# A change to a kernel

A Trainium2 kernel in raw Bass. Each change is traced through the code before it is run; then its result is given, and at the end why.

## The inputs

From the reference program:

~~~python
kernel_name = 'mk_decoder_preln_d2_seqx_r8_6da7cf'
~~~

The reference program's inputs, by name, type and shape:

~~~text
x: float32 [16, 128, 128]
ctx_1024: float32 [16, 128, 128]
L0_attn_mask: bool [256, 256]
L0_attn_Wq: float32 [128, 128]
L0_attn_Wk: float32 [128, 128]
L0_attn_Wv: float32 [128, 128]
L0_attn_Wout: float32 [128, 128]
L0_xattn_w_out: float32 [128, 128]
L0_xattn_b_out: float32 [128]
L0_ffn_W_exp: float32 [128, 512]
L0_ffn_b_exp: float32 [512]
L0_ffn_up_weights: float32 [9, 256, 2, 2]
L0_ffn_up_bias: float32 [512]
L0_ffn_down_weights: float32 [9, 256, 2, 2]
L0_ffn_W_con: float32 [512, 128]
L0_ffn_b_con: float32 [128]
L0_ffn_down_bias: float32 [128]
L1_attn_W_Q: float32 [512, 128]
L1_attn_W_K: float32 [512, 128]
L1_attn_W_V: float32 [512, 128]
L1_attn_W_g_w: float32 [512, 128]
L1_attn_W_g_b: float32 [512]
L1_attn_W_O: float32 [128, 512]
L1_attn_decay_log: float32 [8]
L1_xattn_Wq: float32 [128, 128]
L1_xattn_bq: float32 [128]
L1_xattn_Wk: float32 [128, 128]
L1_xattn_bk: float32 [128]
L1_xattn_Wv: float32 [128, 128]
L1_xattn_bv: float32 [128]
L1_xattn_Wo: float32 [128, 128]
L1_xattn_bo: float32 [128]
L1_ffn_Wr: float32 [128, 8]
L1_ffn_br: float32 [8]
L1_ffn_W1: float32 [8, 128, 512]
L1_ffn_b1: float32 [8, 512]
L1_ffn_W2: float32 [8, 512, 128]
L1_ffn_b2: float32 [8, 128]
~~~

## The kernel

This version passes the check below. Parts that the changes do not touch are left out, as marked.

~~~python
import numpy as np
from contextlib import ExitStack
import concourse.bass as bass
from concourse import mybir
FP32 = mybir.dt.float32
BF16 = mybir.dt.bfloat16
I32 = mybir.dt.int32
U32 = mybir.dt.uint32
ALU = mybir.AluOpType
ACT = mybir.ActivationFunctionType
AX = mybir.AxisListType
B = 16
T = 128
D = 128
EPS = 1e-5
G, J = 4, 4
DH = D // (G * J)
EARLY, LATE = slice(0, 12), slice(12, B)
class Core:
    def __init__(self, nc, ctx):
        self.nc, self.ctx = nc, ctx
# ... lines 22 to 24 left out
        self.rstd = self.sb("rstd", [T, B, 1])
        self.dev = self.sb("dev", [T, B])
        self.var = self.sb("var", [T, B])
# ... lines 28 to 31 left out
        self.ones = self.sb("ones", [128, 128])
# ... lines 33 to 35 left out
        self.bank = [ctx.enter_context(nc.psum_tensor(f"bank{i}", [128, 512], FP32)) for i in range(8)]
        self.layer_sems = []
    def sb(self, name, shape, dt=FP32):
        return self.ctx.enter_context(self.nc.sbuf_tensor(name, shape, dt))
# ... lines 40 to 54 left out
def variance(core, dve, seqs, s_var, n=0):
    st, mean, dev, var = core.stats[:, seqs, :], core.mean[:, seqs, 0], core.dev[:, seqs], core.var[:, seqs]
# ... lines 57 to 65 left out
def inverse_deviation(core, pool, seqs, s_var, s_rstd, n=0):
# ... lines 67 to 74 left out
class AttnMem:
    def __init__(self, core, part):
        def sb(name, shape, dt=FP32):
            return part.enter_context(core.nc.sbuf_tensor(name, shape, dt))
# ... lines 79 to 94 left out
        self.wq, self.wk, self.wv = (sb(f"at_{w}", [D, D]) for w in ("wq", "wk", "wv"))
        self.ctx = sb("at_ctx", [T, B, D])
        self.bias = sb("at_bias", [T, D])
Q = 4
K_SLOTS = 3
GROUPS = B // Q
V = 2 * B
LO, HI = 5, 4
def spin(core, pe, bank, n):
    for _ in range(n):
        pe.matmul(bank[:, 0:128], core.ident_b[:, :], core.ident_b[:, :], start=True, stop=True)
# ... lines 106 to 133 left out
def attention(core, m, f, lin, a, sems, then):
# ... lines 135 to 139 left out
     col_made, biased, up_done, gelu_done, down_done, ff_done, ff_stat) = sems.at
# ... lines 141 to 145 left out
    scale = float(DH) ** -0.5
    SELF, CROSS = range(GROUPS), range(GROUPS, 2 * GROUPS)
# ... lines 148 to 185 left out
        for dst, src in ((lin.gap, "c_gap"), (lin.tri, "c_tri"), (lin.gate_bias, "gate_bias_col")):
# ... lines 187 to 202 left out
        for dst, src in ((lin.wq, "lin_WqT"), (lin.wk, "lin_WkT"), (lin.wv, "lin_WvT"), (lin.wg, "lin_WgT")):
# ... lines 204 to 225 left out
    def gpsimd(pool):
        def inverse(vg):
            seqs = slice(Q * (vg % GROUPS), Q * (vg % GROUPS) + Q)
            pool.wait_ge(varied, 6 * (vg + 1))
            pool.tensor_tensor(core.var[:, seqs], core.var[:, seqs], core.eps[:, seqs], ALU.add).then_inc(rstd, 1)
            pool.wait_ge(rstd, 3 * vg + 1)
            pool.tensor_tensor(core.rstd[:, seqs, 0], core.var[:, seqs], core.neg_half[:, seqs], ALU.pow)\
                .then_inc(rstd, 1)
            pool.wait_ge(rstd, 3 * vg + 2)
            pool.tensor_tensor(m.shift[:, seqs], m.neg_mean[:, seqs], core.rstd[:, seqs, 0], ALU.mult)\
                .then_inc(rstd, 1)
# ... lines 237 to 243 left out
        def residual(g):
            seqs = slice(Q * (g % GROUPS), Q * (g % GROUPS) + Q)
# ... lines 246 to 249 left out
        def values(g):
            seqs = slice(Q * (g - GROUPS), Q * (g - GROUPS) + Q)
# ... lines 252 to 255 left out
        def fold(step):
# ... lines 257 to 268 left out
            else:
                pool.wait_ge(folded, step)
                dst, one, two = fold_views(row, f.part, forward=not down)
                pool.tensor_tensor(dst, one, two, ALU.add).then_inc(folded, 1)
        def fold_bias(stage):
            row, w, n = (f.bias_lo, f.w_lo, stage) if stage < LO else (f.bias_hi, f.w_hi, stage - LO)
            part = f.part_lo if stage < LO else f.part_hi
# ... lines 276 to 282 left out
            dst, one, two = fold_views(row, part, forward=True)
# ... lines 284 to 340 left out
    def scalar(act):
        def normalise(s):
# ... lines 343 to 347 left out
            act.activation(m.n[:, g % 2, s % Q, :], core.x[:, b, :], ACT.Identity,
                           bias=m.shift[:, b:b + 1], scale=core.rstd[:, b, :]).then_inc(normed, 1)
        def copy_round(r):
# ... lines 351 to 363 left out
            else:
                if kind == "k" and g >= 2:
                    act.wait_ge(k_made, Q * (g - 1))
                dst = m.kT if kind == "k" else m.q
# ... lines 368 to 375 left out
        def copy_mix(i):
            cols = slice(0 if i - 1 < V else 2, 3 if i >= 2 else 2)
# ... lines 378 to 429 left out
    def vector(dve):
        def vary(vg):
            seqs = slice(Q * (vg % GROUPS), Q * (vg % GROUPS) + Q)
            st, dev, var = core.stats[:, seqs, :], core.dev[:, seqs], core.var[:, seqs]
# ... lines 434 to 493 left out
        ones = m.v[:, :, :, :, :].rearrange("p s b h w -> p (s b h w)")\
# ... lines 495 to 731 left out
class FoldMem:
    def __init__(self, core, part):
        sb = core.sb
        def sb_part(name, shape):
            return part.enter_context(core.nc.sbuf_tensor(name, shape, FP32))
# ... lines 737 to 743 left out
        self.part = sb_part("fo_part", [D, 2, H3])
# ... lines 745 to 761 left out
class LinMem:
    def __init__(self, core):
        sb = core.sb
        self.wq, self.wk, self.wv, self.wg = (sb(f"li_{w}", [D, C4 * 128]) for w in ("wq", "wk", "wv", "wg"))
        self.wo = sb("li_wo", [128, C4, D])
        self.gate_bias = sb("li_gate_bias", [128, C4])
        self.decay = sb("li_decay", [T, H4])
        self.gap = sb("li_gap", [T, T])
        self.tri = sb("li_tri", [T, T])
        self.mask = sb("li_mask", [T, H4, T])
        self.loaded = core.keep_sem("li_loaded")
# ... lines 773 to 786 stand in the diff
        self.iota = sb("au_iota", [128, T])
        self.ctx = sb("au_ctx", [T, 2, Q, D])
        self.loaded, self.zeroed, self.scaled = core.sems("ac", "loaded zeroed scaled")
        self.ctx_loaded = core.sems("ac", "ctx_loaded0 ctx_loaded1")
    def load_ctx(self, sp, a, g):
# ... lines 792 to 798 stand in the diff
        sp.dma_start(self.out_bias[:, :], a["L1_xattn_bo"].partition_broadcast(T)).then_inc(self.loaded, 16)
        self.load_ctx(sp, a, 0)
        self.load_ctx(sp, a, 1)
        sp.wait_ge(self.zeroed, 3)
        for dst, src in zip(self.bias, ("L1_xattn_bq", "L1_xattn_bk", "L1_xattn_bv")):
            for i in range(Q):
                sp.dma_start(dst[0:1, i, :], a[src].unsqueeze(0)).then_inc(self.loaded, 16)
    def make_constants(self, pool):
        for t in self.bias:
            pool.memset(t[:, :, :], 0.0).then_inc(self.zeroed, 1)
# ... lines 809 to 816 stand in the diff
     clipped, raised, tanhed, v_copied, zeroed, phi_done, a_done, decayed, num_done, den_done, inv_done,
     y_done, y_turned, gated, out_done, x_done) = core.sems(
        "li",
# ... lines 820 to 833 stand in the diff
    bank_a, bank_num = core.bank[4:6], (core.bank[1], core.bank[7])
    bank_y, bank_z = bank_num
    ro_var, ro_rstd = then.s_var, then.s_rstd
    half = H4 // 2
# ... lines 838 to 853 stand in the diff
    exp_k, exp_q = sb("li_exp_k", [128, C4, T]), sb("li_exp_q", [128, C4, T])
    phi_k = sb("li_phi_k", [128, C4, T])
    phi_q = sb("li_phi_q", [128, C4, T])
    v = sb("li_v", [T, H4, V1])
    tanh = sb("li_tanh", [128, C4, T])
    am = sb("li_am", [T, H4, T])
    den, inv = sb("li_den", [T, H4]), sb("li_inv", [T, H4])
# ... lines 861 to 873 stand in the diff
    lag = sb("au_lag", [128, HALVES, 8])
    w, w_tot, w_inv = sb("au_w", [128, HALVES, TOP]), sb("au_w_tot", [128, HALVES]), sb("au_w_inv", [128, HALVES])
# ... lines 876 to 893 stand in the diff
        normalise(core, dve, n[:, :], 0).then_inc(normed, 1)
    def vector(dve):
        def prepare(b):
            dve.wait_ge(turned, b)
            normalise(core, dve, n[:, :], b).then_inc(normed, 1)
# ... lines 899 to 912 left out
        def divide(b):
# ... lines 914 to 919 left out
            dve.reciprocal(inv[:, :], den[:, :]).then_inc(inv_done, 1)
# ... lines 921 to 932 left out
        def finish(b):
# ... lines 934 to 936 left out
            dve.bn_stats(core.stats[:, b, :], core.x[:, b, :]).then_inc(stat, 1)
        def step(b, first=False, left=2):
# ... lines 939 to 955 left out
        dve.wait_ge(s_rstd, 2 * groups)
        step(0, first=True)
        with dve.Fori(1, B - 2) as b:
            step(b)
        dve.wait_ge(stat, EARLY.stop)
        variance(core, dve, EARLY, au_early)
        step(B - 2, left=1)
        def au_prepare(g, par):
            for i in range(Q):
# ... lines 965 to 983 stand in the diff
        gate(B - 2)
        decay(B - 1)
        finish(B - 2)
        divide(B - 1)
        gate(B - 1)
        finish(B - 1)
        dve.wait_ge(stat, B)
        variance(core, dve, LATE, au_var)
        au_prepare(1, 1)
        dve.wait_ge(au_rstd, 2)
# ... lines 994 to 1000 stand in the diff
            dve.wait_ge(corr_copied, i + 1)
            dve.max(top_v[:, i, :], corr[:, i, :]).then_inc(top, 1)
        dve.wait_ge(top, HALVES)
        for i in range(HALVES):
            dve.max_index(top_i[:, i, :], top_v[:, i, :], corr[:, i, :]).then_inc(idx, 1)
        dve.tensor_tensor(w[:, :, :], top_v[:, :, 0:TOP], top_v[:, :, 0:1].to_broadcast([128, HALVES, TOP]),
                          ALU.subtract).then_inc(coded, 1)
        dve.wait_ge(idx, HALVES)
        dve.tensor_copy(lag[:, :, :], top_i[:, :, :]).then_inc(coded, 1)
        dve.wait_ge(w_exp, 1)
        dve.tensor_reduce(w_tot[:, :], w[:, :, :], AX.X, ALU.add).then_inc(w_sum, 1)
        dve.wait_ge(w_sum, 1)
        dve.reciprocal(w_inv[:, :], w_tot[:, :]).then_inc(w_sum, 1)
        dve.wait_ge(w_sum, 2)
        dve.tensor_tensor(w[:, :, :], w[:, :, :], w_inv[:, :].unsqueeze(2).to_broadcast([128, HALVES, TOP]),
                          ALU.mult).then_inc(w_sum, 1)
        dve.wait_ge(w_sum, 3)
        dve.wait_ge(coded, 2)
        for i in range(HALVES):
            for k in range(TOP):
                dve.tensor_scalar(pick[:, i, k, :], iota[:, :], lag[:, i, k:k + 1], w[:, i, k:k + 1],
                                  ALU.is_equal, ALU.mult).then_inc(kernels, 1)
        count = HALVES * TOP
        for step in (2, 1):
            dve.wait_ge(kernels, count)
# ... lines 1026 to 1037 stand in the diff
                              core.x[:, Q * g:Q * g + Q, :], ALU.add).then_inc(au_x_done, 1)
# ... lines 1039 to 1051 stand in the diff
            variance(core, dve, four_seqs(g), ro_var, g)
            if g >= 1:
                then.dve_prepare(dve, g - 1)
        then.dve_prepare(dve, groups - 1)
    def gpsimd(pool):
        au.make_constants(pool)
        inverse_deviation(core, pool, EARLY, au_early, au_early_rstd)
# ... lines 1059 to 1080 stand in the diff
    def act_turn(act, b, bank=bank_k):
        act.wait_ge(turned, b + 1)
        act.activation(nT[:, :], bank[:, 0:T], ACT.Copy).then_inc(n_copied, 1)
    def scalar(act):
        def turn(b):
            act_turn(act, b, bank_v)
        def features(b):
            for i, (proj, bank, clip, ex) in enumerate(((k_proj, bank_k, clip_k, exp_k),
                                                        (q_proj, bank_q, clip_q, exp_q))):
                act.wait_ge(proj, b + 1)
                act.activation(clip[:, :, :], by_chunk(bank[:, :]), ACT.Relu, scale=-1.0)\
                    .then_inc(clipped, 1)
                act.wait_ge(clipped, 2 * b + i + 1)
                act.activation(ex[:, :, :], clip[:, :, :], ACT.Exp, scale=-1.0).then_inc(raised, 1)
        def values(b, first=False):
# ... lines 1096 to 1098 left out
            act.activation(v[:, :, 0:K4], bank_v[:, :].rearrange("p (h w) -> p h w", h=H4), ACT.Copy)\
                .then_inc(v_copied, 1)
        def gates(b, first=False):
# ... lines 1102 to 1104 left out
            for c in range(C4):
                ins = act.activation(tanh[:, c, :], bank_g[:, c * T:(c + 1) * T], ACT.Tanh,
                                     bias=m.gate_bias[:, c:c + 1], scale=0.5)
            ins.then_inc(tanhed, 1)
        features(0)
        values(0, first=True)
        turn(1)
        gates(0, first=True)
        with act.Fori(1, B - 1) as b:
            features(b)
            values(b)
            turn(b + 1)
            gates(b)
# ... lines 1118 to 1140 stand in the diff
        act.wait_ge(k_turned, 1)
        act.activation(kern_t[:, :], core.bank[4][:, 0:BH], ACT.Copy).then_inc(k_copied, 1)
        for r in range(2):
# ... lines 1144 to 1159 stand in the diff
        mm.then_inc(proj, 1)
    def pe_turn(pe):
        pe.wait_ge(normed, 1)
        pe.transpose(bank_k[:, 0:T], n[:, :], core.ident[:, :]).then_inc(turned, 1)
    def pe_keys(pe):
        pe.wait_ge(m.loaded, 80)
        pe.wait_ge(n_copied, 1)
        pe_project(pe, m.wk, bank_k, k_proj)
    def pe_queries(pe):
        pe_project(pe, m.wq, bank_q, q_proj)
    def pe_values_and_gate(pe):
        pe.matmul(bank_v[:, :], nT[:, :], m.wv[:, :], start=True, stop=True).then_inc(v_proj, 1)
        pe_project(pe, m.wg, bank_g, gate_proj)
    def tensor(pe):
        def turn(b):
            pe.wait_ge(v_copied, b)
            pe.wait_ge(normed, b + 1)
            pe.transpose(bank_v[:, 0:T], n[:, :], core.ident[:, :]).then_inc(turned, 1)
# ... lines 1178 to 1181 left out
        def project_v(b):
            pe.matmul(bank_v[:, :], nT[:, :], m.wv[:, :], start=True, stop=True).then_inc(v_proj, 1)
# ... lines 1184 to 1194 left out
        def numerator(b, first=False):
            pe.wait_ge(v_copied, b + 1)
# ... lines 1197 to 1217 left out
        def step(b, first=False, left=2):
# ... lines 1219 to 1223 left out
            numerator(b, first)
# ... lines 1225 to 1229 left out
                turn(b + 2)
        turn(1)
        step(0, first=True)
        with pe.Fori(1, B - 2) as b:
            step(b)
# ... lines 1235 to 1295 stand in the diff
        pe.wait_ge(kernels, 5)
        spin(core, pe, core.bank[7], 14)
        pe.wait_ge(kernels, HALVES * TOP + 2)
        for i in range(HALVES):
            mm = pe.transpose(core.bank[4][:, i * 128:(i + 1) * 128], pick[:, i, 0, :], core.ident[:, :])
# ... lines 1301 to 1334 stand in the diff
    programs.pe_turn, programs.pe_keys, programs.pe_queries = pe_turn, pe_keys, pe_queries
    programs.pe_values_and_gate = pe_values_and_gate
    return programs
E6 = 8
H6 = 512
# ... lines 1340 to 1357 left out
class RouteMem:
    def __init__(self, core):
        sb = core.sb
        self.wr, self.br = sb("ro_wr", [D, E6]), sb("ro_br", [T, E6])
        self.iota = sb("ro_iota", [T, E6])
# ... lines 1363 to 1367 left out
        self.place = sb("ro_place", [128, 3])
# ... lines 1369 to 1372 left out
        self.loaded, = core.sems("rc", "loaded")
    def load(self, sp, a):
        for dst, src in ((self.wr, a["L1_ffn_Wr"]), (self.br, a["L1_ffn_br"].partition_broadcast(T)),
# ... lines 1376 to 1379 left out
            sp.dma_start(dst[:, :], src).then_inc(self.loaded, 16)
        sp.dma_start(self.trial_bits[:, :, :].rearrange("t i e -> t (i e)"),
                     a["c_trial_bits"].partition_broadcast(T)).then_inc(self.loaded, 16)
        sp.dma_start(self.b1[:, :, :], a["moe_b1_col"].rearrange("p (e c) -> p e c", e=E6)).then_inc(self.loaded, 16)
        sp.dma_start(self.b2[:, :, :].rearrange("p e d -> p (e d)"),
                     a["L1_ffn_b2"].rearrange("e d -> (e d)").partition_broadcast(T)).then_inc(self.loaded, 16)
def experts(core, m, a, out, ctx, sems):
    nc = core.nc
    groups = B // Q
# ... lines 1389 to 1391 left out
    wr, br, iota, trial_bits, same, earlier, lanes, lane, place, kinds, spare, b1, b2 = (
        m.wr, m.br, m.iota, m.trial_bits, m.same, m.earlier, m.lanes, m.lane, m.place, m.kinds, m.spare, m.b1, m.b2)
    (made, s_var, s_rstd, normed, turned, n_copied, step, levelled, summed, slotted, slots_turned, split,
     coded, stored) = core.sems(
# ... lines 1396 to 1403 left out
    bank_n, bank_l, bank_c, bank_v = core.bank[4:6], core.bank[6], core.bank[3], core.bank[7]
    bank_x, bank_up, bank_y, bank_m = core.bank[0], core.bank[1:3], core.bank[5:8], core.bank[3:5]
# ... lines 1406 to 1417 left out
    def sb(name, shape, dt=FP32):
        return ctx.enter_context(nc.sbuf_tensor(name, shape, dt))
    n, nT = sb("mo_n", [T, B, ROW]), sb("mo_nT", [D, 2, Q * T])
# ... lines 1421 to 1435 left out
    part = sb("mo_part", [128, 2, T])
# ... lines 1437 to 1458 left out
    def fetch(eng, g):
        seqs = slice(Q * g, Q * g + Q)
# ... lines 1461 to 1525 left out
    def scalar(act):
# ... lines 1527 to 1534 left out
        def copy_x(e):
            act.wait_ge(*x_turned(e + 1))
            first, count = (0, 3) if e % 2 == 0 else (3, 2)
            act.activation(xT[:, e // 2 % 2, first * 128:(first + count) * 128], bank_x[:, 0:count * 128],
                           ACT.Copy).then_inc(x_copied.sem, 1)
        def bias(e):
# ... lines 1541 to 1543 left out
            for r, (tile, at, _) in enumerate(places(e)):
                ins = act.activation(gb2[at, e % 2, r, :], b2[at, e, :], ACT.Copy,
                                     scale=rows[at, e // 2, tile, D + e:D + e + 1])
# ... lines 1547 to 1549 left out
        for e in range(E6):
            for c in range(CH6):
                act.wait_ge(*up_done(CH6 * e + c + 1))
                act.activation(h[:, c, 0:width(e)], bank_up[c % 2][:, 0:width(e)], ACT.Silu,
                               bias=b1[:, e, c:c + 1]).then_inc(silu_done.sem, 1)
# ... lines 1555 to 1564 left out
    def pe_turn(pe, g):
        pe.wait_ge(normed, Q * (g + 1))
        if g >= 2:
            pe.wait_ge(n_copied, g - 1)
        for i in range(Q):
            mm = pe.transpose(bank_n[g % 2][:, i * T:(i + 1) * T], n[:, Q * g + i, 0:D], core.ident[:, :])
        mm.then_inc(turned, 1)
    def tensor(pe):
# ... lines 1573 to 1611 left out
        def mapping(e):
            pair, odd = divmod(e, 2)
# ... lines 1614 to 1629 left out
        def turn_x(e):
            pe.wait_ge(x_in[e], 48 if e % 2 == 0 else 32)
            first, count = (0, 3) if e % 2 == 0 else (3, 2)
# ... lines 1633 to 1677 left out
    def vector(dve):
        steps = 0
        def done(ins):
# ... lines 1681 to 1685 left out
        for dst, src in ((lanes_b, lanes), (same_b, same), (earlier_b, earlier), (spare_b, spare)):
# ... lines 1687 to 1702 left out
        second = done(dve.tensor_tensor(tmp[:, :, :], tmp[:, :, :], per_token(red[:, :]), ALU.is_equal))
# ... lines 1704 to 1708 left out
        inverse = done(dve.reciprocal(tot[:, :], tot[:, :]))
# ... lines 1710 to 1712 left out
        scaled = done(dve.tensor_tensor(ex[:, :, :], ex[:, :, :], per_token(tot[:, :]), ALU.mult))
# ... lines 1714 to 1720 left out
        for i in range(ROUNDS):
# ... lines 1722 to 1733 left out
            last = done(dve.scalar_tensor_tensor(
# ... lines 1735 to 1755 left out
        dve.tensor_tensor(slots[:, :], part[:, 0, :], part[:, 1, :], ALU.add).then_inc(slotted, 1)
# ... lines 1757 to 1772 left out
        for k in range(3):
            dve.tensor_scalar(codes[:, k, 0, :, :], hi[:, :, :], float(k), lane[:, 0:1],
                              ALU.is_equal, ALU.mult).then_inc(coded, 1)
            dve.scalar_tensor_tensor(out=codes[:, k, 1, :, :].rearrange("t b e -> t (b e)"), in0=flat(hi),
                                     scalar=float(k), in1=kind[0][:, :], op0=ALU.is_equal, op1=ALU.mult)\
                .then_inc(coded, 1)
        dve.wait_ge(*cast(4))
        def mark(e):
            if e >= 2:
                dve.wait_ge(*mapped(e - 1))
            for k in range(2):
                seqs = slice(B // 2 * k, B // 2 * k + B // 2)
# ... lines 1785 to 1787 left out
        def index(e):
            pair, odd = divmod(e, 2)
# ... lines 1790 to 1801 left out
        def gate(e):
            dve.wait_ge(*down_done(e + 1))
            dve.wait_ge(*biased(e + 1))
# ... lines 1805 to 1819 left out
        for g in range(groups):
            seqs = slice(Q * g, Q * g + Q)
# ... lines 1822 to 1829 left out
    programs.dve_prepare, programs.pe_turn, programs.pool_first = dve_prepare, pe_turn, pool_first
    return programs
def decoder(nc, a, out):
    with ExitStack() as ctx:
        core = Core(nc, ctx)
        lin = LinMem(core)
        with ExitStack() as part:
            f = FoldMem(core, part)
            m = AttnMem(core, part)
        au, ro = AutoMem(core), RouteMem(core)
        sems = AttnSems(core)
        with ExitStack() as part:
            part.enter_context(nc.sbuf_tensor("last_y", [T, B * D + 2 * T], FP32))
            third = experts(core, ro, a, out, part, sems)
        with ExitStack() as part:
            second = linear_and_correlation(core, lin, au, ro, a, part, third)
        first = attention(core, m, f, lin, a, sems, second)
        with nc.Block() as block:
            @block.sync
            def _(sp):
                first.sync(sp)
                second.sync(sp)
                third.sync(sp)
            @block.gpsimd
            def _(pool):
                first.gpsimd(pool)
                second.gpsimd(pool)
# ... lines 1857 to 1863 left out
            def _(dve):
                first.vector(dve)
                second.vector(dve)
                third.vector(dve)
            @block.tensor
            def _(pe):
                first.tensor(pe)
                second.tensor(pe)
                third.tensor(pe)
def _constants():
    p = np.arange(128)
    c = {"c_ident": np.eye(128, dtype=np.float32)}
    c["c_mask_j"] = (p[:, None] // DH % J == np.arange(J)).astype(np.float32)
# ... lines 1877 to 1885 stand in the diff
    odd = row % 2
    c["c_place"] = np.stack([64 * odd, np.where(odd, 64 + REST, CAP), np.where(odd, 64 - REST, 4 * B * T)], axis=1)\
        .astype(np.float32)
    unused = p % 64 >= REST
    number = np.cumsum(unused) - 1 + SPARE * np.arange(PAIRS)[:, None]
    c["c_spare"] = np.stack([np.broadcast_to(T * unused, number.shape), number * unused], axis=1)        .reshape(2 * PAIRS, 128).T.astype(np.float32)
    fill, seq = 2 + np.arange(B * E6) % E6, np.arange(B * E6) // E6
    c["c_kinds"] = np.concatenate([seq + B * fill, -B * fill, B * (1 - fill)]).astype(np.float32)
    same = row[:, None] == row[None, :]
    c["c_same"] = same.astype(np.float32)
# ... lines 1896 to 1914 left out
def _butterfly_bias(w, high):
    n, parts = (1 << HI, 1 << LO) if high else (1 << LO, 1 << HI)
    pair, part = np.arange(n // 2), np.arange(parts)
# ... lines 1918 to 1926 left out
    return np.ascontiguousarray(np.concatenate(out, axis=1))
# ... lines 1928 to 1960 left out
~~~

## The check

Each version is built for the chip and then run in the instruction-level simulator with its race detector on. The run must end, and the outputs must be finite and agree with the reference within bounds. A version can fail by a data race, a semaphore race, a deadlock, NaN or inf, wrong values, a read of memory that it has not written, or a refusal by the build. The simulator fills memory that was never written with NaN and refuses most reads of bytes that still belong to an earlier tile.

## Change 1, to the kernel above

~~~diff
--- before.py
+++ after.py
@@ -773,14 +773,13 @@
 NH5 = 16
 D5 = D // NH5
 TOP = 4
-COS, SIN, CAS, SAC = range(4)
+REAL, CORR, CROSS, EVEN, ODD, BACK, TURNED = range(7)
 BH = B * NH5
 HALVES = BH // 128
 class AutoMem:
     def __init__(self, core):
         sb = core.sb
-        self.dft = sb("au_dft", [T, 4, T])
-        self.inv = sb("au_inv", [T, T])
+        self.dft = sb("au_dft", [T, 7, T])
         self.wq, self.wk, self.wv, self.wo = (sb(f"au_{w}", [D, D]) for w in ("wq", "wk", "wv", "wo"))
         self.bias = [sb(f"au_bias_{w}", [T, Q, D]) for w in ("q", "k", "v")]
         self.out_bias = sb("au_out_bias", [T, D])
@@ -792,7 +791,7 @@
         sp.dma_start(self.ctx[:, g % 2, :, :], a["ctx_1024"][Q * g:Q * g + Q].rearrange("b t d -> t b d"))\
             .then_inc(self.ctx_loaded[g % 2], 16)
     def load(self, sp, a):
-        sp.dma_start(self.dft[:, :, :], a["c_dft"].rearrange("p (k t) -> p k t", k=4)).then_inc(self.loaded, 16)
+        sp.dma_start(self.dft[:, :, :], a["c_dft"].rearrange("p (k t) -> p k t", k=7)).then_inc(self.loaded, 16)
         for dst, src in ((self.wq, "auto_WqT"), (self.wk, "auto_WkT"), (self.wv, "auto_WvT"), (self.wo, "auto_WoT"),
                          (self.iota, "c_iota")):
             sp.dma_start(dst[:, :], a[src]).then_inc(self.loaded, 16)
@@ -809,8 +808,7 @@
         pool.wait_ge(self.loaded, 16 * (7 + 3 * Q))
         for t in self.bias:
             pool.tensor_scalar(t[0:1, :, :], t[0:1, :, :], float(T), None, ALU.mult).then_inc(self.scaled, 1)
-        pool.tensor_scalar(self.inv[:, :], self.dft[:, CAS, :], 1.0 / T, None, ALU.mult).then_inc(self.scaled, 1)
-        pool.wait_ge(self.scaled, 4)
+        pool.wait_ge(self.scaled, 3)
 def linear_and_correlation(core, m, au, ro, a, ctx, then):
     nc = core.nc
     (s_var, s_rstd, stat, au_early, au_early_rstd, normed, turned, n_copied, k_proj, q_proj, gate_proj, v_proj,
@@ -820,14 +818,14 @@
         "var rstd stat au_var au_rstd normed turned n_copied k_proj q_proj gate_proj v_proj clipped "
         "raised tanhed v_copied zeroed phi_done a_done decayed num_done den_done inv_done y_done y_turned "
         "gated out_done x_done")
-    (au_var, au_rstd, au_stat, au_normed, q_turned, c_turned, zq_copied, zc_copied, projected,
-     spectra, odd_done, even_done, diff_done, summed, corr_done, corr_copied, top, idx, coded, w_sum, w_exp,
-     kernels, k_turned, k_copied, k_spec, k_spec_copied, biased, y_cos_done, y_sin_done, conv_done, o_done,
+    (au_var, au_rstd, au_stat, au_normed, transformed, z_copied, projected, k_biased, q_biased, crossed,
+     paired, v_copied5, v_biased, summed, corr_done, corr_copied, top, idx, coded, w_sum, w_exp,
+     kernels, k_turned, k_copied, k_spec, k_spec_copied, biased, y_even_done, y_odd_done, o_done,
      o_copied, wo_done, au_x_done) = core.sems(
         "au",
-        "var rstd stat normed q_turned c_turned zq_copied zc_copied projected spectra "
-        "odd_done even_done diff_done summed corr_done corr_copied top idx coded w_sum w_exp kernels "
-        "k_turned k_copied k_spec k_spec_copied biased y_cos_done y_sin_done conv_done o_done o_copied "
+        "var rstd stat normed transformed z_copied projected k_biased q_biased crossed "
+        "paired v_copied v_biased summed corr_done corr_copied top idx coded w_sum w_exp kernels "
+        "k_turned k_copied k_spec k_spec_copied biased y_even_done y_odd_done o_done o_copied "
         "wo_done x_done")
     groups = B // Q
     bank_q, bank_k, bank_g, bank_v = core.bank[0], core.bank[6], core.bank[2], core.bank[3]
@@ -838,16 +836,16 @@
     V1 = K4 + 1
     def by_chunk(ap):
         return ap.rearrange("p (c t) -> p c t", c=C4)
-    dft, inv_dft, wq, wk, wv, wo, iota, cx = au.dft, au.inv, au.wq, au.wk, au.wv, au.wo, au.iota, au.ctx
+    dft, wq, wk, wv, wo, iota, cx = au.dft, au.wq, au.wk, au.wv, au.wo, au.iota, au.ctx
     bias, out_bias, ctx_loaded = au.bias, au.out_bias, au.ctx_loaded
-    bank_zq, bank_zc = core.bank[0], core.bank[6]
-    bank_qc, bank_qs, bank_ke, bank_ko = core.bank[2:6]
-    bank_vc, bank_vs = core.bank[1], core.bank[7]
+    bank_zz, bank_c = (core.bank[0], core.bank[6]), (core.bank[0], core.bank[6])
+    bank_kk, bank_qq = (core.bank[3], core.bank[7]), (core.bank[2], core.bank[1])
+    bank_x, bank_vv = core.bank[4], core.bank[5]
     def four(ap):
         return ap.rearrange("p (i d) -> p i d", i=Q)
     def sb(name, shape, dt=FP32):
         return ctx.enter_context(nc.sbuf_tensor(name, shape, dt))
-    y_cos, oT = sb("au_y", [T, B, D]), sb("au_oT", [D, 2, T])
+    y_even, oT = sb("au_y", [T, B, D]), sb("au_oT", [D, 2, 2 * T])
     n = sb("li_n", [T, D])
     nT = sb("li_nT", [D, T])
     clip_k, clip_q = sb("li_clip_k", [128, C4, T]), sb("li_clip_q", [128, C4, T])
@@ -861,13 +859,11 @@
     y = sb("li_y", [T, H4, K4])
     yT = sb("li_yT", [128, C4, T])
     n_au = sb("au_n", [T, 2, Q, D])
-    zq = sb("au_zq", [D, 2, 2, T])
-    zc = sb("au_zc", [D, 2, 2, T])
-    q_cas, q_sac = sb("au_q_cas", [T, Q, D]), sb("au_q_sac", [T, Q, D])
-    k_even = sb("au_k_even", [T, Q, D])
-    even, odd = sb("au_even", [T, 2, Q, D]), sb("au_odd", [T, 2, Q, D])
-    v_cos, v_sin = sb("au_v_cos", [T, B, D]), sb("au_v_sin", [T, B, D])
-    spec = sb("au_spec", [T, B, NH5])
+    z = sb("au_z", [D, 2, 2 * T])
+    q_sp, k_sp5 = sb("au_q_sp", [T, 2, Q, D]), sb("au_k_sp5", [T, 2, Q, D])
+    prod = sb("au_prod", [T, 2, 2, Q, D])
+    v_sp = sb("au_v_sp", [T, B, D])
+    spec = sb("au_spec", [T, 2, B, NH5])
     corr = sb("au_corr", [128, HALVES, T])
     top_v = sb("au_top_v", [128, HALVES, 8])
     top_i = sb("au_top_i", [128, HALVES, 8], U32)
@@ -876,18 +872,18 @@
     pick = sb("au_pick", [128, HALVES, TOP, T])
     kern_t = sb("au_kern_t", [T, BH])
     k_sp = sb("au_k_sp", [T, 2, B, NH5])
-    y_sin = sb("au_y_sin", [T, B, D])
-    def by_head(eng, y_cos, v, r, g, done):
+    y_odd = sb("au_y_odd", [T, B, D])
+    def by_head(eng, dst, r, g, done):
         seqs = slice(Q * g, Q * g + Q)
         k = k_sp[:, r, seqs, :].rearrange("p b h -> p (b h)").unsqueeze(2).to_broadcast([T, Q * NH5, D5])
-        eng.tensor_tensor(y_cos[:, seqs, :].rearrange("p i (h d) -> p (i h) d", d=D5),
-                          v[:, seqs, :].rearrange("p i (h d) -> p (i h) d", d=D5), k, ALU.mult)\
+        eng.tensor_tensor(dst[:, seqs, :].rearrange("p i (h d) -> p (i h) d", d=D5),
+                          v_sp[:, seqs, :].rearrange("p i (h d) -> p (i h) d", d=D5), k, ALU.mult)\
             .then_inc(done, 1)
     def sync(sp):
         au.load(sp, a)
         ro.load(sp, a)
         for g in range(2, groups):
-            sp.wait_ge(c_turned, Q * (g - 1))
+            sp.wait_ge(transformed, Q * (g - 1))
             au.load_ctx(sp, a, g)
     def dve_first(dve):
         dve.wait_ge(s_rstd, 2)
@@ -965,19 +961,20 @@
                 normalise(core, dve, n_au[:, par, i, :], Q * g + i).then_inc(au_normed, 1)
         def correlate(g, par):
             dve.wait_ge(projected, Q * (g + 1))
-            for dst, bank, b in ((q_cas[:, :, :], bank_qc, bias[0]), (k_even[:, :, :], bank_ke, bias[1]),
-                                 (q_sac[:, :, :], bank_qs, bias[0])):
-                dve.tensor_tensor(dst, four(bank[:, :]), b[:, :, :], ALU.add).then_inc(spectra, 1)
-            dve.wait_ge(spectra, 5 * g + 3)
-            dve.tensor_tensor(odd[:, par, :, :], four(bank_ko[:, :]), q_sac[:, :, :], ALU.mult)\
-                .then_inc(odd_done, 1)
-            dve.tensor_tensor(v_cos[:, Q * g:Q * g + Q, :], four(bank_vc[:, :]), bias[2][:, :, :], ALU.add)\
-                .then_inc(spectra, 1)
-            dve.tensor_copy(v_sin[:, Q * g:Q * g + Q, :], four(bank_vs[:, :])).then_inc(spectra, 1)
+            if g >= 2:
+                dve.wait_ge(paired, g - 1)
+            dve.tensor_tensor(k_sp5[:, par, :, :], four(bank_kk[par][:, :]), bias[1][:, :, :], ALU.add)\
+                .then_inc(k_biased, 1)
+            dve.wait_ge(k_biased, g + 1)
+            dve.tensor_tensor(prod[:, par, 1, :, :], four(bank_x[:, :]), k_sp5[:, par, :, :], ALU.mult)\
+                .then_inc(crossed, 1)
+            dve.tensor_tensor(q_sp[:, par, :, :], four(bank_qq[par][:, :]), bias[0][:, :, :], ALU.add)\
+                .then_inc(q_biased, 1)
         def head_sums(g, par):
-            dve.wait_ge(diff_done, g + 1)
-            dve.tensor_reduce(spec[:, bass.ds(Q * g, Q), :],
-                              even[:, par, :, :].rearrange("p i (h d) -> p i h d", d=D5), AX.X, ALU.add)\
+            dve.wait_ge(crossed, g + 1)
+            dve.wait_ge(paired, g + 1)
+            dve.tensor_reduce(spec[:, :, Q * g:Q * g + Q, :].rearrange("p k i h -> p k (i h)"),
+                              prod[:, par, :, :, :].rearrange("p k i (h d) -> p k (i h) d", d=D5), AX.X, ALU.add)\
                 .then_inc(summed, 1)
         dve.wait_ge(au_early_rstd, 2)
         au_prepare(0, 0)
@@ -994,7 +991,7 @@
         for g in range(groups):
             correlate(g, g % 2)
             if g + 2 < groups:
-                dve.wait_ge(q_turned, Q * (g + 1))
+                dve.wait_ge(transformed, Q * (g + 1))
                 au_prepare(g + 2, g % 2)
             head_sums(g, g % 2)
         for i in range(HALVES):
@@ -1026,12 +1023,6 @@
             dve.tensor_tensor(pick[:, :, 0:step, :], pick[:, :, 0:step, :], pick[:, :, step:2 * step, :],
                               ALU.add).then_inc(kernels, 1)
             count += 1
-        def convolve(g):
-            seqs = slice(Q * g, Q * g + Q)
-            dve.wait_ge(y_cos_done, g + 1)
-            dve.wait_ge(y_sin_done, g + 1)
-            dve.tensor_tensor(y_cos[:, seqs, :], y_cos[:, seqs, :], y_sin[:, seqs, :], ALU.add)\
-                .then_inc(conv_done, 1)
         def au_finish(g):
             dve.wait_ge(wo_done, Q * (g + 1))
             dve.tensor_tensor(core.x[:, Q * g:Q * g + Q, :], four(core.bank[2 + g % 2][:, :]),
@@ -1039,13 +1030,11 @@
             dve.wait_ge(au_x_done, g + 1)
             for b in range(Q * g, Q * g + Q):
                 dve.bn_stats(core.stats[:, b, :], core.x[:, b, :]).then_inc(au_stat, 1)
-        dve.wait_ge(k_spec_copied, 2)
+        dve.wait_ge(k_spec_copied, 1)
+        dve.wait_ge(v_biased, groups)
+        for g in range(groups):
+            by_head(dve, y_even, 0, g, y_even_done)
         dve.wait_ge(biased, B)
-        by_head(dve, y_cos, v_cos, 0, 0, y_cos_done)
-        for g in range(1, groups):
-            by_head(dve, y_cos, v_cos, 0, g, y_cos_done)
-            convolve(g - 1)
-        convolve(groups - 1)
         for g in range(groups):
             au_finish(g)
             dve.wait_ge(au_stat, Q * (g + 1))
@@ -1059,22 +1048,23 @@
         inverse_deviation(core, pool, LATE, au_var, au_rstd)
         for g in range(groups):
             par = g % 2
-            pool.wait_ge(spectra, 5 * g + 2)
+            pool.wait_ge(q_biased, g + 1)
             if g >= 2:
                 pool.wait_ge(summed, g - 1)
-            pool.tensor_tensor(even[:, par, :, :], q_cas[:, :, :], k_even[:, :, :], ALU.mult)\
-                .then_inc(even_done, 1)
-            pool.wait_ge(odd_done, g + 1)
-            pool.wait_ge(even_done, g + 1)
-            pool.tensor_tensor(even[:, par, :, :], even[:, par, :, :], odd[:, par, :, :], ALU.subtract)\
-                .then_inc(diff_done, 1)
+            pool.tensor_tensor(prod[:, par, 0, :, :], q_sp[:, par, :, :], k_sp5[:, par, :, :], ALU.mult)\
+                .then_inc(paired, 1)
+            pool.wait_ge(v_copied5, g + 1)
+            pool.tensor_tensor(v_sp[0:1, Q * g:Q * g + Q, :], v_sp[0:1, Q * g:Q * g + Q, :], bias[2][0:1, :, :],
+                               ALU.add).then_inc(v_biased, 1)
         pool.wait_ge(au_normed, B)
         with pool.Fori(0, B) as b:
             pool.tensor_tensor(core.x[:, b, :], core.x[:, b, :], out_bias[:, :], ALU.add).then_inc(biased, 1)
         pool.wait_ge(k_spec_copied, 2)
+        pool.wait_ge(v_biased, groups)
         for g in range(groups):
-            by_head(pool, y_sin, v_sin, 1, g, y_sin_done)
-        pool.wait_ge(conv_done, groups)
+            by_head(pool, y_odd, 1, g, y_odd_done)
+        pool.wait_ge(y_odd_done, groups)
+        pool.wait_ge(y_even_done, groups)
         then.pool_first(pool)
         for g in range(groups):
             inverse_deviation(core, pool, four_seqs(g), ro_var, ro_rstd, g)
@@ -1118,23 +1108,22 @@
         features(B - 1)
         values(B - 1)
         gates(B - 1)
-        def copy_transforms(b, par, reused=True):
-            act.wait_ge(q_turned, b + 1)
-            if reused:
+        def copy_transforms(b):
+            act.wait_ge(transformed, b + 1)
+            if b >= 2:
                 act.wait_ge(projected, b - 1)
-            act.activation(zq[:, par, :, :], bank_zq[:, 0:2 * T].rearrange("p (k t) -> p k t", k=2),
-                           ACT.Copy).then_inc(zq_copied, 1)
-            act.wait_ge(c_turned, b + 1)
-            act.activation(zc[:, par, :, :], bank_zc[:, 0:2 * T].rearrange("p (k t) -> p k t", k=2),
-                           ACT.Copy).then_inc(zc_copied, 1)
-        for par in range(2):
-            copy_transforms(par, par, reused=False)
-        with act.Fori(1, B // 2) as i:
-            for par in range(2):
-                copy_transforms(2 * i + par, par)
+            act.activation(z[:, b % 2, :], bank_zz[b % 2][:, 0:2 * T], ACT.Copy).then_inc(z_copied, 1)
+        def copy_values(g):
+            act.wait_ge(projected, Q * (g + 1))
+            act.activation(v_sp[:, Q * g:Q * g + Q, :], four(bank_vv[:, :]), ACT.Copy).then_inc(v_copied5, 1)
+        for b in range(B):
+            copy_transforms(b)
+            if b and b % Q == 0:
+                copy_values(b // Q - 1)
+        copy_values(groups - 1)
         for i in range(HALVES):
             act.wait_ge(corr_done, i + 1)
-            act.activation(corr[:, i, :], core.bank[i][:, 0:T], ACT.Copy, scale=1.0 / D5)\
+            act.activation(corr[:, i, :], bank_c[i][:, 0:T], ACT.Copy, scale=1.0 / D5)\
                 .then_inc(corr_copied, 1)
         act.wait_ge(coded, 1)
         act.activation(w[:, :, :], w[:, :, :], ACT.Exp).then_inc(w_exp, 1)
@@ -1144,16 +1133,13 @@
             act.wait_ge(k_spec, r + 1)
             act.activation(k_sp[:, r, :, :], core.bank[5 + r][:, 0:BH].rearrange("p (b h) -> p b h", b=B),
                            ACT.Copy).then_inc(k_spec_copied, 1)
-        def copy_o(b, par, reused=True):
-            act.wait_ge(o_done, b + 1)
-            if reused:
-                act.wait_ge(wo_done, b - 1)
-            act.activation(oT[:, par, :], core.bank[par][:, 0:T], ACT.Copy).then_inc(o_copied, 1)
-        for par in range(2):
-            copy_o(par, par, reused=False)
-        with act.Fori(1, B // 2) as i:
-            for par in range(2):
-                copy_o(2 * i + par, par)
+        def copy_o(i):
+            act.wait_ge(o_done, i + 1)
+            if i >= 2:
+                act.wait_ge(wo_done, 2 * (i - 1))
+            act.activation(oT[:, i % 2, :], core.bank[i % 2][:, 0:2 * T], ACT.Copy).then_inc(o_copied, 1)
+        for i in range(B // 2):
+            copy_o(i)
     def pe_project(pe, w, bank, proj):
         for c in range(C4):
             mm = pe.matmul(bank[:, c * T:(c + 1) * T], w[:, c * 128:(c + 1) * 128], nT[:, :], start=True, stop=True)
@@ -1235,61 +1221,78 @@
         step(B - 2, left=1)
         def transform(b):
             g, i = b // Q, b % Q
-            if b >= 1:
-                pe.wait_ge(zq_copied, b)
+            if b >= 2:
+                pe.wait_ge(z_copied, b - 1)
+            pe.wait_ge(ctx_loaded[g % 2], 16 * (g // 2 + 1))
+            pe.matmul(bank_zz[b % 2][:, T:2 * T], cx[:, g % 2, i, :], dft[:, REAL, :], start=True, stop=True)
             pe.wait_ge(au_normed, b + 1)
-            pe.matmul(bank_zq[:, 0:2 * T], n_au[:, g % 2, i, :],
-                      dft[:, CAS:SAC + 1, :].rearrange("p k t -> p (k t)"), start=True, stop=True)\
-                .then_inc(q_turned, 1)
-            if b >= 1:
-                pe.wait_ge(zc_copied, b)
-            pe.wait_ge(ctx_loaded[g % 2], 16 * (g // 2 + 1))
-            pe.matmul(bank_zc[:, 0:2 * T], cx[:, g % 2, i, :],
-                      dft[:, COS:SIN + 1, :].rearrange("p k t -> p (k t)"),
-                      start=True, stop=True).then_inc(c_turned, 1)
-        def project(b, first, last):
+            pe.matmul(bank_zz[b % 2][:, 0:T], n_au[:, g % 2, i, :], dft[:, REAL, :], start=True, stop=True)\
+                .then_inc(transformed, 1)
+        def project_kq5(b):
             g, i = b // Q, b % Q
             cols = slice(i * D, (i + 1) * D)
-            if first == 0:
-                pe.wait_ge(zq_copied, b + 1)
-                pe.wait_ge(zc_copied, b + 1)
-            for bank, z, wgt, reader, place in (
-                    (bank_qc, zq[:, b % 2, 0, :], wq, spectra, 5 * g - 4),
-                    (bank_ke, zc[:, b % 2, COS, :], wk, spectra, 5 * g - 3),
-                    (bank_qs, zq[:, b % 2, 1, :], wq, spectra, 5 * g - 2),
-                    (bank_ko, zc[:, b % 2, SIN, :], wk, odd_done, g),
-                    (bank_vc, zc[:, b % 2, COS, :], wv, spectra, 5 * g - 1),
-                    (bank_vs, zc[:, b % 2, SIN, :], wv, spectra, 5 * g))[first:last]:
-                if i == 0 and g >= 1:
-                    pe.wait_ge(reader, place)
-                mm = pe.matmul(bank[:, cols], z, wgt[:, :], start=True, stop=True)
-            if last == 6:
-                mm.then_inc(projected, 1)
+            pe.wait_ge(z_copied, b + 1)
+            if i == 0 and g >= 2:
+                pe.wait_ge(k_biased, g - 1)
+                pe.wait_ge(q_biased, g - 1)
+            pe.matmul(bank_kk[g % 2][:, cols], z[:, b % 2, T:2 * T], wk[:, :], start=True, stop=True)
+            pe.matmul(bank_qq[g % 2][:, cols], z[:, b % 2, 0:T], wq[:, :], start=True, stop=True)
+        def project_vx5(b):
+            g, i = b // Q, b % Q
+            cols = slice(i * D, (i + 1) * D)
+            if i == 0 and g >= 1:
+                pe.wait_ge(v_copied5, g)
+            pe.matmul(bank_vv[:, cols], z[:, b % 2, T:2 * T], wv[:, :], start=True, stop=True)
+            if i == 0 and g >= 1:
+                pe.wait_ge(crossed, g)
+            for r in range(2):
+                mm = pe.matmul(bank_x[64 * r:64 * r + 64, cols], z[:, b % 2, 64 - 64 * r:128 - 64 * r], wq[:, :],
+                               start=True, stop=True)
+            mm.then_inc(projected, 1)
         attend(B - 1)
         transform(0)
         out(B - 2)
         numerator(B - 1)
-        project(0, 0, 4)
+        project_kq5(0)
+        project_vx5(0)
         turn_y(B - 1)
         transform(1)
         out(B - 1)
-        project(1, 0, 4)
+        project_kq5(1)
+        project_vx5(1)
+        transform(2)
+        for b in range(2, Q):
+            transform(b + 1)
+            project_kq5(b)
+            project_vx5(b)
         pe.wait_ge(gated, B)
         pe.wait_ge(x_done, B)
-        project(0, 4, 6)
-        transform(2)
-        project(1, 4, 6)
-        for b in range(2, B):
-            if b + 1 < B:
-                transform(b + 1)
-            project(b, 0, 6)
+        for g in range(1, groups):
+            b = Q * g
+            project_kq5(b)
+            transform(b + 1)
+            project_kq5(b + 1)
+            project_vx5(b)
+            transform(b + 2)
+            project_vx5(b + 1)
+            project_kq5(b + 2)
+            transform(b + 3)
+            project_vx5(b + 2)
+            if b + Q < B:
+                transform(b + Q)
+            project_kq5(b + 3)
+            project_vx5(b + 3)
+        pe.wait_ge(z_copied, B)
         for i in range(HALVES):
             seqs = B // HALVES
             pe.wait_ge(summed, groups // HALVES * (i + 1))
-            pe.wait_ge(spectra, 5 * groups)
-            pe.matmul(core.bank[i][:, 0:T],
-                      spec[:, seqs * i:seqs * (i + 1), :].rearrange("p b h -> p (b h)"), inv_dft[:, :],
-                      start=True, stop=True).then_inc(corr_done, 1)
+            for k in range(2):
+                mm = pe.matmul(bank_c[i][:, 0:T],
+                               spec[:, k, seqs * i:seqs * (i + 1), :].rearrange("p b h -> p (b h)"),
+                               dft[:, CORR + k, :], start=(k == 0), stop=(k == 1))
+            mm.then_inc(corr_done, 1)
+            if i == 0:
+                pe.wait_ge(k_biased, groups)
             spin(core, pe, core.bank[7], 12)
         pe.wait_ge(kernels, 1)
         spin(core, pe, core.bank[7], 16)
@@ -1301,34 +1304,37 @@
         mm.then_inc(k_turned, 1)
         spin(core, pe, core.bank[7], 6)
         pe.wait_ge(k_copied, 1)
-        for r, k in enumerate((CAS, SAC)):
-            pe.matmul(core.bank[5 + r][:, 0:BH], dft[:, k, :], kern_t[:, :], start=True, stop=True)\
+        for r in range(2):
+            pe.matmul(core.bank[5 + r][:, 0:BH], dft[:, EVEN + r, :], kern_t[:, :], start=True, stop=True)\
                 .then_inc(k_spec, 1)
-        def inverse(b):
-            g, i = b // Q, b % Q
-            if i == 0:
-                pe.wait_ge(conv_done, g + 1)
-            if b >= 2:
-                pe.wait_ge(o_copied, b - 1)
-            pe.matmul(core.bank[b % 2][:, 0:T], y_cos[:, b, :], inv_dft[:, :], start=True, stop=True)\
-                .then_inc(o_done, 1)
-        def wo_out(b):
-            g, i = b // Q, b % Q
-            pe.wait_ge(o_copied, b + 1)
-            if i == 0 and g >= 2:
-                pe.wait_ge(au_x_done, g - 1)
-            pe.matmul(core.bank[2 + g % 2][:, i * D:(i + 1) * D], oT[:, b % 2, :], wo[:, :],
-                      start=True, stop=True).then_inc(wo_done, 1)
+        def inverse(p):
+            if p % 2 == 0:
+                pe.wait_ge(y_even_done, p // 2 + 1)
+                pe.wait_ge(y_odd_done, p // 2 + 1)
+            if p >= 2:
+                pe.wait_ge(o_copied, p - 1)
+            for i in range(2):
+                for k, y5 in enumerate((y_even, y_odd)):
+                    mm = pe.matmul(core.bank[p % 2][:, i * T:(i + 1) * T], y5[:, 2 * p + i, :], dft[:, BACK + k, :],
+                                   start=(k == 0), stop=(k == 1))
+            mm.then_inc(o_done, 1)
+        def wo_out(p):
+            pe.wait_ge(o_copied, p + 1)
+            for b in (2 * p, 2 * p + 1):
+                g, i = b // Q, b % Q
+                if i == 0 and g >= 2:
+                    pe.wait_ge(au_x_done, g - 1)
+                pe.matmul(core.bank[2 + g % 2][:, i * D:(i + 1) * D], oT[:, p % 2, (b % 2) * T:(b % 2 + 1) * T],
+                          wo[:, :], start=True, stop=True).then_inc(wo_done, 1)
         spin(core, pe, core.bank[7], 16)
-        pe.wait_ge(y_cos_done, 2)
-        spin(core, pe, core.bank[7], 8)
+        pe.wait_ge(y_even_done, 1)
+        spin(core, pe, core.bank[7], 4)
         inverse(0)
-        for b in range(B):
-            if b + 1 < B:
-                inverse(b + 1)
-            wo_out(b)
-            if b == B - 3:
-                then.pe_turn(pe, 0)
+        for p in range(B // 2):
+            if p + 1 < B // 2:
+                inverse(p + 1)
+            wo_out(p)
+        then.pe_turn(pe, 0)
     programs = Programs(sync, gpsimd, scalar, vector, tensor)
     programs.s_var, programs.s_rstd = s_var, s_rstd
     programs.dve_first, programs.act_turn = dve_first, act_turn
@@ -1877,9 +1883,18 @@
     gap = p[None, :] - p[:, None]
     c["c_gap"] = np.maximum(gap, 0).astype(np.float32)
     c["c_tri"] = (gap >= 0).astype(np.float32)
-    angle = 2 * np.pi * (p[:, None] * p[None, :] % T) / T
+    freq, second = p % 64 + 64 * (p == 64), p >= 64
+    angle = 2 * np.pi * (freq[:, None] * p[None, :] % T) / T
     cos, sin = np.cos(angle), np.sin(angle)
-    c["c_dft"] = np.concatenate([cos, sin, cos + sin, cos - sin], axis=1).astype(np.float32)
+    sin[[0, 64]] = 0
+    weight = np.where((p == 0) | (p == 64), 1.0, 2.0)[:, None] / T
+    imaginary = ((p > 64)[:, None] * np.ones(T)).astype(bool)
+    back = weight * np.where(imaginary, sin, cos)
+    turned = weight * np.where(second[:, None], -cos, sin)
+    turned[64] = 0
+    c["c_dft"] = np.concatenate([np.where(imaginary, sin, cos).T, weight * cos,
+                                 weight * np.where(second[:, None], -sin, sin), cos.T, sin.T, back, turned],
+                                axis=1).astype(np.float32)
     c["c_iota"] = np.tile(p.astype(np.float32), (128, 1))
     c["c_expert"] = (np.arange(E6) - E6).astype(np.float32)
     row = p % E6
~~~

### Trace

1. The diff, in order.
- `AutoMem`: `dft` goes from [T,4,T] to [T,7,T] and `inv` is dropped. `load` uses k=7. `make_constants` loses one `scaled` increment and waits for 3.
- Semaphore list: `transformed`, `z_copied`, `k_biased`, `q_biased`, `crossed`, `paired`, `v_copied5`, `v_biased`, `y_even_done` and `y_odd_done` replace older names.
- Banks: zz and c are (0,6), kk (3,7), qq (2,1), x 4, vv 5.
- SBUF: `oT` goes from [D,2,T] to [D,2,2*T]; `z`, `q_sp`, `k_sp5`, `prod`, `v_sp`, a two-plane `spec` and `y_odd` are new.
- `by_head` and the sync wait on `transformed`.
- DVE: `correlate`, `head_sums`, no `convolve`, `by_head` for y_even.
- Pool: `paired`, the row 0 bias of v, y_odd, final waits.
- ACT: `copy_transforms`, `copy_values`, `copy_o` over pairs.
- PE: `transform`, `project_kq5`, `project_vx5`, a new schedule, a two-matmul correlation, paired `inverse`/`wo_out`, and `then.pe_turn(pe, 0)` at the end.
- Constants: seven packed real transform matrices.

2. Is the transform right? Slots 0..64 hold cosine sums and 65..127 sine sums of frequencies 1..63. `prod[..0]` with `weight*cos` gives (QcKc+QsKs)cos. `bank_x` swaps the halves of q, so rows 1..63 hold Qs·Kc with +sin and rows 65..127 hold Qc·Ks with -sin; rows 0 and 64 have weight zero from `sin[[0, 64]] = 0`. The old form q_cas·Kc - q_sac·Ks is the Hartley form of the same correlation. The missing q bias in `bank_x` could only touch row 64, whose weight is zero. For the output, BACK and TURNED give Vc(Kc cos + Ks sin) + Vs(Kc sin - Ks cos), matching the old v_cos·cas + v_sin·sac. The numbers agree.

3. Loads and constants count: dft 1, five weights and iota, out_bias 1, biases 12, total 19 = 7 + 3*4. `scaled` has three increments and waits for 3. Both agree.

4. PE/ACT handshake, first trips. transform(0) writes bank 0 and transform(1) bank 6. transform(2) waits `z_copied` 1. copy 2 waits `projected` 1, given by project_vx5(0). transform(4) waits `z_copied` 3 and `au_normed` 5; `au_prepare(1, 1)` on DVE needs only x up to B-1, and out(B-1) has been issued. No cycle.
Middle: transform(8), before project_kq5(7), waits `au_normed` 9. `au_prepare(2, 0)` follows correlate(0), which needs `projected` 4. project_vx5(8) waits `v_copied5` 2; copy_values(1) follows copy 8 and needs `projected` 8. Both are met.
Last: transform(12) needs `au_normed` 13, from DVE loop g=1 after correlate(1) (`projected` 8). project_kq5(12) waits `k_biased` 2. copy_values(3) needs `projected` 16. No deadlock appears.

5. PSUM reuse. Bank 4 is rewritten after `crossed` g, bank 5 after `v_copied5` g, banks 3/7 and 2/1 after `k_biased`/`q_biased` g-1. Banks 1 and 7 are first written after `gated` B and `x_done` B. The spin on bank 7 follows `k_biased` 4. `bank_x` outputs start at partitions 0 and 64 with 64 columns, positions the Trainium skill permits. The start flag of one half clears only its own quadrants. The accumulating pairs in `bank_c` and in `inverse` are consecutive, so no other start clears them midway.

6. SBUF rings in correlation. `k_sp5[par]` and `q_sp[par]` are rewritten after `paired` g-1; `prod[.., 0]` after `summed` g-1. `prod[.., 1]` is written and reduced on DVE, with `k_biased` g+1 waited between the old reduce and the new write. `z[:, b % 2]` is rewritten after `projected` b-1. These close.

7. Who orders the first read of `dft`? Formerly transform(0) began its matmuls after `pe.wait_ge(au_normed, b + 1)`. That wait carried `loaded`: pool waits 16*19 in `make_constants`, then does `inverse_deviation(... au_early_rstd)`, then DVE waits that and runs `au_prepare`. Now the first matmul reads `dft[:, REAL, :]` after only `pe.wait_ge(ctx_loaded[g % 2], 16 * (g // 2 + 1))`. `ctx_loaded0` belongs to another DMA. The Trainium skill's DMA page says two DMAs on one queue are not ordered. The earlier `attend(B - 1)` depends on feature work that DVE issues before its `au_early_rstd` wait, as far as the printed lines show; parts of `step` are left out. This is a missing order, though the load would usually land long before.

8. Does the larger `oT` still fit where it is assumed to be? `decoder` opens one ExitStack holding `last_y` of `[T, B * D + 2 * T]` and the experts' tiles, closes it, then opens another holding the tiles of `linear_and_correlation`. Closing frees the bytes, so both stacks begin at the same base. The placeholder must cover the first tiles of the second stage, which stay alive while the experts begin: `au_y` [T,B,D] and `au_oT`.
Old: B*D + 2*T = 2048 + 256 = 2304 elements, exactly `au_y` 2048 plus `au_oT` 2*128 = 256.
New: `au_oT` is 2*256 = 512 elements, so the pair takes 2560. `last_y` is unchanged. `oT[:, 0, :]` lies at 2048..2303; `oT[:, 1, :]` lies at 2304..2559, past the placeholder. The experts' first `sb` tile printed is `n = mo_n` [T, B, ROW], starting at 2304. `oT[:, 1, :]` therefore shares bytes with the first row(s) of `mo_n`.

9. Are the two users ordered by something else? DVE runs `au_finish(1)`, which waits `wo_done` 8, so wo_out(0..3) are complete. It then does `variance`, and with g = 1 calls `then.dve_prepare(dve, 0)`, the experts' normalisation of group 0 into `n`; `pe_turn` waits `normed` and reads `n[:, Q * g + i, 0:D]`. Its body is left out, but its inputs are `ro_rstd` of group 0 and x, neither of which depends on pairs 4..7.
Meanwhile ACT runs `copy_o(5)` and `copy_o(7)`, writing `oT[:, 1, :]`; PE reads it in `wo_out(5)` and `wo_out(7)`. copy_o(5) waits `o_done` 6 and `wo_done` 8, neither coming from `dve_prepare`. DVE waits for `wo_done` 12 only in `au_finish(2)`, after dve_prepare(0). So ACT's write of pair 5 and DVE's write of `mo_n` sequence 0 have no order. Pair 7 likewise can overwrite the normalised row before `pe_turn(pe, 0)` reads it; that PE call now comes after all pairs.
Could a wait on the DVE side save this? `wo_done` 16 is awaited only in `au_finish(3)`, two groups later. It does not close.

10. Other growth: `dft` minus `inv` adds 1 KiB, `oT` adds 1 KiB, `spec` adds 1 KiB, while v, z and the q/k tiles shrink by more. Final waits on `y_odd_done` and `y_even_done` protect the tiles that pool's first experts work may alias, but not `oT`.

11. Weighing. Step 8 gives an overlap by arithmetic, and step 9 shows two engines writing it without order on any schedule; step 7 is a second unordered pair, met earlier. Both are unordered accesses to SBUF. The race detector is expected to report one of them before values are compared; wrong values would be the consequence otherwise.

Verdict before the run: it fails with a data race (chance of passing: 5 in 100).

### Result

The version failed with a data race.

~~~text
RaceCondition: Single-core race (core 0)
WRITE(mo_n) without proper synchronization with prior op READ(au_oT) which is PE instruction #2795, but this WRITE is only synchronized with PE instructions through #2784.
Prior Instruction I-6129 :  PE Matmult wait:S[au_o_copied]>=6 out=[dt.float32@bank2_set+256:[[512, 128], [1, 128]]] in=[dt.float32@au_wo_set:[[128, 128], [1, 128]], dt.float32@au_oT_set+256:[[512, 128], [1, 128]]] start_tensor_calc=True stop_tensor_calc=True tile_size=(128, 128) tile_position=(0, 0)  update:S[au_wo_done]++1
Current Instruction I-2661 : DVE TensorScalarPtr wait:S[mo_rstd]>=2 out=[dt.float32@mo_n_set:[[2176, 128], [1, 128]]] in=[dt.float32@x_set:[[2048, 128], [1, 128]], dt.float32@mean_set:[[16, 128], [1, 1]], dt.float32@rstd_set:[[16, 128], [1, 1]]] op0=AluOpType.subtract reverse0=False op1=AluOpType.mult reverse1=False apply_transpose=False is_tensor_scalar_addr=False is_scalar_tensor_tensor=False is_tensor_tensor_scan=False negate_second_output=False  update:S[mo_normed]++1
~~~

## Trying a fix

Steps 8 and 9 found this. The PE read of `au_oT_set+256` under `au_o_copied` >= 6 is the first product of `wo_out(5)`; DVE, writing `mo_n` for sequence 0, knows PE only through #2784. The placeholder `last_y` must again cover `au_y` plus the doubled `au_oT`.

~~~diff
--- before.py
+++ after.py
@@ -1846,5 +1846,5 @@
         sems = AttnSems(core)
         with ExitStack() as part:
-            part.enter_context(nc.sbuf_tensor("last_y", [T, B * D + 2 * T], FP32))
+            part.enter_context(nc.sbuf_tensor("last_y", [T, B * D + 4 * T], FP32))
             third = experts(core, ro, a, out, part, sems)
         with ExitStack() as part:
~~~

With 2048 + 512 = 2560 elements reserved, `mo_n` starts where `au_oT` ends, so `dve_prepare` no longer touches either half. The experts' tiles move up by 1 KiB per partition, which could exceed the space or meet other live tiles. `y_odd` is the main one: PE now reads it until the last `inverse`, and the left-out experts' tiles may reach it. The `dft` order of step 7 was not reported although those reads come earlier. A pass is likely. Chance of passing: 86 in 100.

The patched version passed the check.

The run confirms that reserving 2560 elements removes the report and brings no new one; the patched version was not run on a chip. The patch cures the fault by separating the tiles, so the change keeps all its lines and the early `dve_prepare` stays. It gives up 1 KiB per partition during the experts' stage. The forecast's worry over `y_odd` guessed at left-out tiles; the check reported nothing there.

## Why change 1 failed

Tiles of two stages that share bytes need an order between their users; where there is none, the bytes must be kept apart. The last two `ExitStack` scopes in `decoder` make the sharing. Before the change `au_y` and `au_oT` ended exactly at 2304, the end of `last_y`, so the early start of the experts was safe. A chip could be harmed: the Trainium skill's overview says that engines are unsynchronized and meet only through semaphores, so DVE may overwrite values that PE still has to read.

The trace in hindsight. Step 8 decided it by arithmetic, and step 9 supplied the missing order; the message names PE's read of pair 5 rather than ACT's write.

One claim is false for the check: step 11 calls step 7's pair "a second unordered pair, met earlier", yet the report concerns `mo_n`, and the patched version passes with the same `dft` lines. Step 7 leaned on left-out parts of `step`. For a chip the run does not settle it. `ctx_loaded` counts another DMA, and by the DMA page each engine's increment lands only after the earlier writes of that same DMA engine, so the count speaks for the `dft` load only as far as both loads use the same engines.

Step 10 is wrong that the q/k tiles shrink: `au_q_cas`, `au_q_sac` and `au_k_even` took 1536 elements, while `au_q_sp` and `au_k_sp5` take 2048. `au_prod` equals the old `au_even` and `au_odd`. The v and z tiles shrink by 2560, so the total still falls. The final waits that step 10 names also do not cover PE's reads of `y_odd`, which go on to the last `inverse`; whether the experts' tiles reach those bytes early rests on left-out lines.

Step 3's "five weights and iota" is five loads, four weights and iota; its total of 19 holds. Step 8 assumed that `mo_n` directly follows the placeholder, and the message agrees with that.

To carry over. When a tile grows in a scope whose bytes a later stage reuses, recount any placeholder sized by hand to cover it, and for any bytes that it leaves uncovered check what orders the later stage's first writes after the tile's last uses.
